# A change to a kernel

A Trainium2 kernel in raw Bass for eight cores. Each change is traced through the code before it is run; then its result is given, and at the end why.

## The inputs

The reference program's inputs, by name, type and shape, before any split over the cores:

~~~text
L0_attn_x: float32 [8, 512, 256]
L0_attn_norm_w: float32 [256]
L0_attn_norm_b: float32 [256]
L0_attn_in_w: float32 [256, 1024]
L0_attn_in_b: float32 [1024]
L0_attn_conv_w: float32 [512, 4]
L0_attn_conv_b: float32 [512]
L0_attn_bc_w: float32 [512, 32]
L0_attn_bc_b: float32 [32]
L0_attn_dtr_w: float32 [512, 16]
L0_attn_dtr_b: float32 [16]
L0_attn_dt_w: float32 [16, 512]
L0_attn_dt_b: float32 [512]
L0_attn_out_w: float32 [512, 256]
L0_attn_out_b: float32 [256]
L0_ffn_wqkv: float32 [2, 256, 1536]
L0_ffn_q_scale: float32 [2, 64]
L0_ffn_k_scale: float32 [2, 64]
L0_ffn_wo: float32 [2, 512, 256]
L0_ffn_ln_g: float32 [2, 256]
L0_ffn_ln_b: float32 [2, 256]
L0_ffn_w1: float32 [2, 256, 1364]
L0_ffn_b1: float32 [2, 1364]
L0_ffn_w2: float32 [2, 682, 256]
L0_ffn_b2: float32 [2, 256]
L1_attn_Wq: float32 [256, 1024]
L1_attn_Wk: float32 [256, 1024]
L1_attn_Wv: float32 [256, 1024]
L1_attn_Wf: float32 [256, 1024]
L1_attn_Wb: float32 [256, 16]
L1_attn_A_log: float32 [16]
L1_attn_dt_bias: float32 [1024]
L1_attn_Wg: float32 [256, 1024]
L1_attn_bg: float32 [1024]
L1_attn_Wo: float32 [1024, 256]
L1_attn_norm_w: float32 [64]
L1_ffn_W1: float32 [1024, 256]
L1_ffn_W2: float32 [256, 1024]
L1_ffn_ln_g: float32 [256]
L1_ffn_ln_b: float32 [256]
L1_ffn_router_W: float32 [128, 256]
L1_ffn_router_b: float32 [128]
L1_ffn_raw_U: float32 [128, 256]
L1_ffn_raw_V: float32 [128, 256]
L1_ffn_gamma: float32 [1, 1, 256]
~~~

## The kernel

This version passes the check below. Parts that the changes do not touch are left out, as marked.

~~~python
from contextlib import ExitStack
import numpy as np
import concourse.bass as bass
from concourse import mybir
F32 = mybir.dt.float32
BF16 = mybir.dt.bfloat16
ACT = mybir.ActivationFunctionType
ALU = mybir.AluOpType
AX = mybir.AxisListType.X
P = 128
CORES = 8
B, L, H = 1, 512, 256
NT = L // P
HC = H // P
LN_EPS = 1e-5
INNER, NS, CONV, DTR = 512, 16, 4, 16
IC = INNER // P
DEPTH, NH, DH, WIN = 2, 8, 64, 128
FI = NH * DH
FC = FI // P
HID = int(H * 4 * 2 / 3)
UC = -(-HID // P)
LAST = HID - (UC - 1) * P
QK_SCALE = 8.0
NORM_SCALE = 256.0
LH, LD = 16, 64
# ... lines 27 to 31 left out
    half = np.arange(0, DH, 2, dtype=np.float32)
# ... lines 33 to 38 left out
    scale = base[None, :] ** power[:, None]
    scale = np.concatenate([scale, scale], -1)
# ... lines 41 to 47 left out
    after = (i[None, :] > i[:, None]).astype(np.float32)
    gap = np.maximum(i[None, :] - 1 - i[:, None], 0)
    steps = np.broadcast_to(i[None, :], (P, P))
    tail = (P - 1 - i)[:, None]
# ... lines 52 to 62 left out
        self.banks, self.filled_sem, self.emptied_sem = banks, filled, emptied
        self.place, self.by, self.nth, count = {}, [], [], {}
        for i, (key, engine) in enumerate(products):
# ... lines 66 to 70 left out
    def bank(self, key):
        return self.banks[self.place[key] % len(self.banks)]
    def claim(self, pe, key):
        before = self.place[key] - len(self.banks)
        if before >= 0:
            pe.wait_ge(self.emptied_sem[self.by[before]], self.nth[before])
        return self.bank(key)
    def filled(self, eng, key):
        eng.wait_ge(self.filled_sem, self.place[key] + 1)
        return self.bank(key)
    def emptied(self, eng, key):
        i = self.place[key]
        eng.wait_ge(self.emptied_sem[self.by[i]], self.nth[i])
# ... lines 84 to 86 left out
        self.nc, self.next = nc, -(-nc.sbuf_base // self.ALIGN) * self.ALIGN
        self.home, self.free = {}, {}
# ... lines 89 to 94 left out
        at = self.next
# ... lines 96 to 100 left out
        for before, after in zip(homes, homes[1:]):
            assert self.home[before][1] == self.home[after][0], homes
        at = self.free.get(homes[0], self.home[homes[0]][0])
        self.free[homes[0]] = at + self.size(shape, dt)
# ... lines 105 to 117 left out
class Chain:
    def __init__(self, eng, sem):
        self.eng, self.sem, self.count = eng, sem, 0
    def __call__(self, instruction):
        self.count += 1
        instruction.then_inc(self.sem, 1)
        self.eng.wait_ge(self.sem, self.count)
def split3(ap, n):
# ... lines 126 to 140 stand in the diff
assert len(POINTS) == HALVES
# ... lines 142 to 168 stand in the diff
    out += [(("xb", f), "act") for f in range(IC)] + [(("z", f), "act") for f in range(IC)]
# ... lines 170 to 172 left out
def stage_one(nc, ctx, block, ps, mem, w, consts):
    def sb(name, shape, dt=F32):
        return mem.new("one_" + name, shape, dt)
    def sem(name):
        return ctx.enter_context(nc.semaphore("one_" + name))
    ident = sb("ident", [P, P])[:]
# ... lines 179 to 184 stand in the diff
    w2 = [sb(f"w2_{l}", [P, UC, H]) for l in range(DEPTH)]
    out_w = sb("out_w", [P, IC, H])
    col = sb("col", [P, 64])
    cols, at = {}, 0
    for name, n in (("norm_w", HC), ("norm_b", HC), ("in_b", 2 * IC), ("conv_b", IC), ("dt_b", IC),
                    ("ln_g", DEPTH * HC), ("ln_b", DEPTH * HC), ("b1", DEPTH * 2 * UC)):
        cols[name] = col[:, at:at + n]
# ... lines 192 to 197 left out
    rows_b = nc.dram_tensor("rows_b", [NS, L], F32).ap()
    zeros = sb("zeros", [1, P])
    zero_row = zeros[0:1, :]
    xf = sb("xf", [P, NT, H])
    xs = sb("xs", [P, NT, H])
    hT = sb("hT", [P, HC * (L + 1)])
    hT_write = hT[:, :].rearrange("p (c t) -> p c t", c=HC)[:, :, 0:L]
    qk = sb("qk", [P, 2, FI])
    vv = sb("vv", [P, 3, FI])
    qT = sb("qT", [P, PAIRS, P])
    kT = sb("kT", [P, 2, PAIRS, P])
    sm = sb("sm", [P, PAIRS, 2, 2 * P])
    zs = sm[:, 0:2, :, :].rearrange("p i h k -> p (i h) k")
# ... lines 211 to 222 stand in the diff
    var = sb("var", [P, NT])
    rstd = sb("rstd", [P, NT])
    ssq = sb("ssq", [P, 2, NH])
    rnorm = sb("rnorm", [P, 2, NH])
    nmax = sb("nmax", [P, PAIRS, 2])
    rsum = sb("rsum", [P, PAIRS, 2])
    xb = sb("xb", [P, IC, L + CONV - 1])
# ... lines 230 to 232 left out
    bcr = sb("bcr", [NS, 3, L])
# ... lines 234 to 239 left out
    decay = ps[:, DECAY_BANK:DECAY_BANK + 2, :]
    bcr_w = sb("bcr_w", [P, IC, 64 + DTR])
# ... lines 242 to 247 stand in the diff
    masks_ready = sem("masks_ready")
    rope_ready = sem("rope_ready")
    setup_chain = sem("setup_chain")
    FB = Banks(block_products(), [ps[:, i, :] for i in range(FFN_BANKS)], sem("blk_filled"),
               {"act": sem("blk_act_emptied"), "dve": sem("blk_dve_emptied")})
    MB = Banks(ssm_products(), [ps[:, i, :] for i in range(FFN_BANKS, 8)], sem("ssm_filled"),
# ... lines 254 to 257 left out
    shifted = [[sem(f"shifted_{l}_{t}") for t in range(NT)] for l in range(DEPTH)]
    x_again = sem("x_again")
    x_added = sem("x_added")
    dve_chain = sem("dve_chain")
    var_ready = sem("var_ready")
    rstd_ready = sem("rstd_ready")
    xn_ready = sem("xn_ready")
    zn_ready = sem("zn_ready")
    opening = {name: sem("opening_" + name) for name in ("var", "xn", "zn")}
    logs_ready = sem("logs_ready")
# ... lines 268 to 275 stand in the diff
    smax_ready = sem("smax_ready")
# ... lines 277 to 282 stand in the diff
    e_ready = sem("e_ready")
    sp_ready = sem("sp_ready")
    dt_ready = sem("dt_ready")
    b_stored = sem("b_stored")
# ... lines 287 to 292 left out
    y_added = sem("y_added")
    gated_ready = sem("gated_ready")
# ... lines 295 to 301 left out
    x_rows = w["L0_attn_x"].rearrange("b (t p) h -> b p t h", p=P)
# ... lines 303 to 314 left out
        for part in range(2):
# ... lines 316 to 339 left out
    def loads_done(eng, *groups):
        for group in groups:
            eng.wait_ge(loaded[group], 16 * len(loads[group]))
    def load_row(sp, n):
        if n >= 2:
            sp.wait_ge(bx_ready, 2 * (n - 1))
        sp.dma_start(brow[:, n % 2, :], rows_b[n].partition_broadcast(P)).then_inc(b_loaded[n % 2], 16)
    def rows_free(sp, point):
        j = HALF_AT.get(point)
        if j is not None and j % 2 and (j + 7) // 2 < NS:
            load_row(sp, (j + 7) // 2)
    def load_next(sp, group):
# ... lines 352 to 360 stand in the diff
        with nc.allow_non_contiguous_dma(reason="per-feature vectors as columns, once"):
            for group in ORDER:
# ... lines 363 to 411 stand in the diff
    def _(pe):
        def mm(out, lhsT, rhs, first, last):
            return pe.matmul(out, lhsT, rhs, start=first, stop=last)
        def close(product, banks):
            product.then_inc(banks.filled_sem, 1)
# ... lines 417 to 435 left out
        def ssm_rows():
            pe.wait_ge(xa_ready, IC)
            loads_done(pe, "ssm_rates")
            bank = MB.claim(pe, ("BCR",))
            for c in range(IC):
                last = mm(bank[0:64 + DTR, :], bcr_w[:, c, :], xa[:, c, :], c == 0, c == IC - 1)
            close(last, MB)
        def ssm_rates():
            MB.emptied(pe, ("BCR",))
            for c in range(IC):
                bank = MB.claim(pe, ("dt", c))
                close(mm(bank, dt_w[:, c * P:(c + 1) * P], bcr[:, 2, :], True, True), MB)
        def ssm_mean():
            bank = MB.claim(pe, ("mean",))
            pe.wait_ge(dt_ready, IC)
            for c in range(IC):
                last = mm(bank[0:NS, :], mean_w[:], dt[:, c, :], c == 0, c == IC - 1)
            close(last, MB)
# ... lines 454 to 464 left out
        def features(l, t):
            if l:
                FB.emptied(pe, ("down", l - 1, t))
            else:
                pe.wait_ge(opening["xn"], t + 1)
            rows = xf if l else xs
            turn(FB, ("hT", l, t), lambda c: rows[:, t, c * P:(c + 1) * P], HC)
        def project(l, t, names):
# ... lines 473 to 475 left out
            for name in names:
# ... lines 477 to 481 left out
                close(last, FB)
# ... lines 483 to 489 stand in the diff
            FB.emptied(pe, ("kT", l, t))
# ... lines 491 to 517 left out
        def turn_sums(l, t):
            bank = FB.claim(pe, ("rb", l, t))
            pe.wait_ge(rwide_ready, l * NT + t + 1)
            for j in range(FC):
                last = pe.transpose(bank[:, j * P:(j + 1) * P], rwide[:, j * P:(j + 1) * P], ident)
            close(last, FB)
# ... lines 524 to 536 left out
        def attend_out(l, t):
# ... lines 538 to 541 left out
            for c in range(FC):
                last = mm(bank[:, 0:H], oT[:, c, :], wo[l][:, c, :], c == 0, c == FC - 1)
            close(last, FB)
# ... lines 545 to 635 stand in the diff
            tables.hold(func)
            return nc.scalar.activation(out, src, func, **kw)
        def free(instruction, banks):
            instruction.then_inc(banks.emptied_sem["act"], 1)
# ... lines 640 to 675 left out
        def inverse_root(dst, src, needed, count, ready):
            act.wait_ge(needed, count)
            roots[0] += 1
            run(dst, src, ACT.Ln).then_inc(logs_ready, 1)
            act.wait_ge(logs_ready, roots[0])
            run(dst, dst, ACT.Exp, scale=-0.5).then_inc(ready, 1)
        def inverse_norms(g):
            act.wait_ge(ssq_ready, g + 1)
            roots[0] += 1
# ... lines 685 to 703 stand in the diff
                i = n * IC + c
                if i == 0:
                    act.wait_ge(dt_ready, IC)
# ... lines 707 to 709 left out
                run(decay[:, i % 2, :], dt[:, c, :], ACT.Exp, scale=-(n + 1.0)).then_inc(decay_ready, 1)
        def decays(point):
# ... lines 712 to 718 left out
        def features(l, t):
            src = FB.filled(act, ("hT", l, t))[:, 0:HC * P]
            free(run(hT_write[:, :, t * P:(t + 1) * P], split3(src, HC), ACT.Copy), FB)
        def square(l, t, i):
            g = l * NT + t
# ... lines 724 to 731 stand in the diff
        def turned_qk(l, t):
            for key, dst in ((("qT", l, t), qT[:]), (("kT", l, t), kT[:, (l * NT + t) % 2])):
                free(run(dst, split3(FB.filled(act, key), PAIRS), ACT.Copy), FB)
        def attention(l, t):
            g = l * NT + t
            lo = 0 if t else P
            def exps(p):
                act.wait_ge(smax_ready, g * PAIRS + p + 1)
# ... lines 740 to 746 left out
            def take(p):
                src = FB.filled(act, ("pT", l, t, p)).rearrange("p (h k q) -> p h k q", h=2, k=2)
# ... lines 749 to 784 stand in the diff
            for a in range(2):
# ... lines 786 to 795 left out
        def stage_two_decays():
# ... lines 797 to 802 stand in the diff
            run(later.decay_k[:], rate[:, 0:LH], ACT.Exp, scale=later.const("tail"))
            run(later.decay_all[:], rate[:, LH:], ACT.Exp, scale=float(P)).then_inc(later.prep["decays"], 1)
        def ffn_features(l, t):
            if t == 0:
                loads_done(act, f"ffn{l}")
# ... lines 808 to 826 stand in the diff
        for t in range(NT):
            features(0, t)
# ... lines 829 to 833 left out
        conv_silus()
# ... lines 835 to 870 stand in the diff
        norms = [0]
        def tt(out, a, b, op):
            return nc.vector.tensor_tensor(out, a, b, op)
        def norm_statistics(src, tiles, step, ready):
            cut = slice(tiles[0], tiles[-1] + 1)
# ... lines 876 to 882 left out
        def norm_rows(src, dst, tiles, signal):
            for t in tiles:
                nc.vector.tensor_scalar(dst[:, t, :], src[:, t, :], mv[:, t, 0:1], rstd[:, t:t + 1],
                                        ALU.subtract, ALU.mult).then_inc(signal, 1)
# ... lines 887 to 971 left out
            add_halves(1)
# ... lines 973 to 1010 stand in the diff
            FB.emptied(dve, ("rb", l, t))
            tt(oT[:], src, oT[:], ALU.mult).then_inc(FB.emptied_sem["dve"], 1)
# ... lines 1013 to 1020 left out
        def stage_two_biases():
            later.loads_done(dve, "setup")
            dve.memset(later.one[:], 1.0)
            dve.memset(later.tiny[:], 1e-5)
            nc.vector.tensor_scalar(later.dtb[:], later.dtb[:], -1.0, None, ALU.mult).then_inc(later.prep["biases"], 1)
        def add_rows(key, t):
            if key == ("wo", 0, 0):
# ... lines 1028 to 1059 stand in the diff
        prepare(dve.memset(pick3[:], 0.0))
        prepare(dve.memset(bc3[:], 0.0))
# ... lines 1062 to 1070 left out
        loads_done(dve, "window")
# ... lines 1072 to 1102 stand in the diff
            loads_done(pool, "rope")
            table = rope_table.rearrange("p (k t d) -> p k t d", k=4, t=NT)
            for l in range(DEPTH):
                for i in range(2):
# ... lines 1107 to 1110 left out
                    for t in range(NT):
# ... lines 1112 to 1123 stand in the diff
            pool.wait_ge(b_loaded[n % 2], 16 * (n // 2 + 1))
            if j - SLOTS >= 2:
                pool.wait_ge(y_added, j - SLOTS - 1)
# ... lines 1127 to 1129 left out
        def sums(j):
            n, half = divmod(j, 2)
# ... lines 1132 to 1151 left out
                inputs(j + SLOTS)
# ... lines 1153 to 1176 stand in the diff
            nc.gpsimd.tensor_tensor(y[:, c, :], y[:, c, :], xb[:, c, CONV - 1:], ALU.mult).then_inc(gated_ready, 1)
        pool.wait_ge(later.prep["unit_max"], 1)
# ... lines 1179 to 1185 stand in the diff
    before = Tensors()
    before.ident, before.xf, before.add_last, before.ssm_out, before.tables = ident, xf, add_last, ssm_out, tables
# ... lines 1188 to 1197 left out
    def scores(t):
        return [(("s", t, j), "dve") for j in range(LH // QUAD)]
# ... lines 1200 to 1225 left out
    def sem(name):
        return ctx.enter_context(nc.semaphore("two_" + name))
# ... lines 1228 to 1230 left out
    s.vt, s.rb = over(["w2_0"], ("vt", [P, KD]), ("rb", [P, NB]))
# ... lines 1232 to 1244 left out
    s.wo, = over(["vv", "qT"], ("wo", [P, KC, H]))
    s.w2t, s.beta, s.top, s.mass, s.kn, s.stat, s.mv, s.var, s.rstd = over(
        ["w1_1"], ("w2t", [P, FFC, H]), ("beta", [P, NT, LH]), ("top", [P, NT, TOPK]),
        ("mass", [P, 4, NT]), ("kn", [P, NT, LH]), ("stat", [P, NT, 6]), ("mv", [P, NT, 2]), ("var", [P, NT]),
        ("rstd", [P, NT]))
# ... lines 1250 to 1252 left out
    s.nT, = over(["qk"], ("nT", [P, HC, L]))
    s.qT, = over(["xa", "dt"], ("qT", [P, KC, L]))
# ... lines 1255 to 1257 left out
    s.kT, = over(["kT"], ("kT", [P, KC, P]))
# ... lines 1259 to 1265 left out
    s.og, s.oT = over(["two_wg"], ("og", [P, KC, P]), ("oT", [P, KC, P]))
# ... lines 1267 to 1288 left out
    for half in range(2):
        part = slice(half * LD, (half + 1) * LD)
# ... lines 1291 to 1296 left out
    def loads_done(eng, *groups):
        for group in groups:
            eng.wait_ge(s.loaded[group], 16 * len(s.loads[group]))
# ... lines 1300 to 1302 left out
    s.loads_done, s.const = loads_done, const
    return s
def stage_two(nc, ctx, block, ps, before, s, result):
    ident, xi, tables = before.ident, before.xf, before.tables
    wq, wk, wf, wg, wb, wo, w1t, w2t, router = s.wq, s.wk, s.wf, s.wg, s.wb, s.wo, s.w1t, s.w2t, s.router
    wv = [s.wv0, s.wv1]
    ubasis, uT, vbasis, rb, one, tiny, neghalf, col = s.ubasis, s.uT, s.vbasis, s.rb, s.one, s.tiny, s.neghalf, s.col
    decay_s, decay_q, decay_k, decay_all = s.decay_s, s.decay_q, s.decay_k, s.decay_all
    xn, zn, xT, nT, qT, big, beta, r = s.xn, s.zn, s.xT, s.nT, s.qT, s.big, s.beta, s.r
    top, mass, k, v, vt, sqs, kn, kT, qd, sm = s.top, s.mass, s.k, s.v, s.vt, s.sqs, s.kn, s.kT, s.qd, s.sm
    og, ogg, osq, state, oT, stat, mv, var, rstd = s.og, s.ogg, s.osq, s.state, s.oT, s.stat, s.mv, s.var, s.rstd
    loads_done, const = s.loads_done, s.const
# ... lines 1315 to 1320 left out
    def sem(name):
        return ctx.enter_context(nc.semaphore("two_" + name))
    BK = Banks(mixer_products(), [ps[:, (FFN_BANKS + i) % 8, :] for i in range(8)], sem("filled"),
# ... lines 1324 to 1326 left out
    var_ready = sem("var_ready")
    rstd_ready = sem("rstd_ready")
# ... lines 1329 to 1361 left out
        def mm(out, lhsT, rhs, first, last):
            return pe.matmul(out, lhsT, rhs, start=first, stop=last)
        def close(product):
            product.then_inc(BK.filled_sem, 1)
# ... lines 1366 to 1536 left out
        def run(out, src, func, **kw):
            tables.hold(func)
            return nc.scalar.activation(out, src, func, **kw)
# ... lines 1540 to 1587 left out
        run(alpha, alpha, ACT.Ln, bias=one[:]).then_inc(alpha_ready, 1)
# ... lines 1589 to 1614 left out
        chain = Chain(dve, dve_chain)
        def tt(out, a, b, op):
            return nc.vector.tensor_tensor(out, a, b, op)
# ... lines 1618 to 1704 left out
        nc.vector.tensor_scalar(wo[:], wo[:], col[:, 2 * HC:2 * HC + 1], None, ALU.mult).then_inc(s.prep["wo"], 1)
# ... lines 1706 to 1720 left out
        chain(nc.vector.scalar_tensor_tensor(out=kn[:], in0=kn[:], scalar=256.0, in1=beta[:],
                                             op0=ALU.mult, op1=ALU.mult))
# ... lines 1723 to 1747 left out
        def tt(out, a, b, op):
            return nc.gpsimd.tensor_tensor(out, a, b, op)
# ... lines 1750 to 1789 left out
def program(nc, aps, result):
    with ExitStack() as ctx:
        mem = Memory(nc)
        ps = ctx.enter_context(nc.psum_tensor("ps", [P, 8, 512], F32))
# ... lines 1794 to 1805 left out
    turned = {"L1_ffn_W1": "W1_turned", "L1_ffn_W2": "W2_turned", "L1_ffn_router_W": "router_turned"}
# ... lines 1807 to 1819 left out
~~~

## The check

Each version is built for the chip and then run in the instruction-level simulator with its race detector on. The run must end, and the outputs must be finite and agree with the reference within bounds. A version can fail by a data race, a semaphore race, a deadlock, NaN or inf, wrong values, a read of memory that it has not written, or a refusal by the build. The simulator fills memory that was never written with NaN and refuses most reads of bytes that still belong to an earlier tile. The race detector takes semaphore waits and drains, with what follows from them, as order. Queue order serves between TensorE's matmuls and transposes, except in the row-tile case below; on another engine it does not order a compute instruction's write after an earlier compute instruction's read, whatever the distance. It also counts as data races, when nothing orders them, two engines on one PSUM bank and 32-partition quadrant, reads included; two matmuls from different row tiles of one tiling mode into one bank and quadrant; and two Pool instructions in which different Q7 cores both read or both write the same 16 partitions, the cores being counted from each operand's start partition. A wait on an engine's compute instruction covers its earlier compute instructions. Most reads of SBUF or PSUM bytes last written under another tensor's name are refused, padding included.

## Change 1, to the kernel above

~~~diff
--- before.py
+++ after.py
@@ -126,15 +126,17 @@
     return ap.rearrange("p (a b) -> p a b", a=n)
 def spread(column, shape):
     return column.unsqueeze(2).to_broadcast(shape)
-ATT = [(l, t) for l in range(DEPTH) for t in range(NT)]
-PAIRS = FC
 FFN_BANKS = 4
 DECAY_BANK = 6
 POOL_GATES = 2
-EARLY = 1
-POINTS = [(0, 1, p) for p in "CD"] + [(0, t, p) for t in (2, 3) for p in "BCD"] \
-    + [("ffn", 0, p) for p in ("norm", 1, 3, 5, "down", "next")] + [("layer", 0), ("layer", 1)] \
-    + [(1, t, p) for t in range(NT) for p in "BCD"] + [("ffn", 1, p) for p in ("norm", 1, 3, 5)]
+ATT = [(l, t) for l in range(DEPTH) for t in range(NT)]
+TILES = DEPTH * NT
+PAIRS = FC
+HIDDEN_BANKS = UC // 2
+def behind(g):
+    return ATT[g - 2] if g >= 2 else None
+POINTS = [(0, 1, p) for p in "BCD"] + [ATT_AT + (p,) for ATT_AT in ((0, 2), (0, 3), (1, 0), (1, 1), (1, 2)) for p in "ABCD"] \
+    + [(1, 3, p) for p in "ABCDE"] + [("tail", i) for i in range(4)]
 HALF_AT = {point: j for j, point in enumerate(POINTS)}
 HALVES = 2 * NS
 SLOTS = 4
@@ -142,27 +144,24 @@
 def score_heads(p):
     return [4 * (p // 2) + 2 * i + p % 2 for i in range(2)]
 def block_products():
+    def hidden(l, t):
+        return [(("h", l, t, b), "dve") for b in range(HIDDEN_BANKS)]
     out = [(("hT", 0, t), "act") for t in range(NT)]
     out += [(("q", 0, 0), "dve"), (("k", 0, 0), "dve"), (("v", 0, 0), "act")]
-    for l in range(DEPTH):
-        out += [(("qT", l, 0), "act"), (("kT", l, 0), "act")]
-        for t in range(NT):
-            ahead = t + 1 < NT
-            out += [(("s", l, t, p), "act") for p in range(PAIRS)]
-            out += [(("q", l, t + 1), "dve"), (("k", l, t + 1), "dve"), (("v", l, t + 1), "act")] if ahead else []
-            out += [(("pT", l, t, p), "act") for p in range(PAIRS)] + [(("rb", l, t), "act"), (("oT", l, t), "dve")]
-            out += [(("qT", l, t + 1), "act"), (("kT", l, t + 1), "act")] if ahead else []
-            out += [(("wo", l, t), "dve")]
-        out += [(("nT", l, t), "act") for t in range(NT)]
-        for f in range(UC):
-            out += [(("gate", l, f), "act"), (("up", l, f), "dve")]
-        if l + 1 < DEPTH:
-            n = l + 1
-            out += [(("down", l, 0), "dve"), (("down", l, 1), "dve"), (("hT", n, 0), "act"), (("down", l, 2), "dve"),
-                    (("q", n, 0), "dve"), (("k", n, 0), "dve"), (("down", l, 3), "dve"), (("v", n, 0), "act"),
-                    (("hT", n, 1), "act"), (("hT", n, 2), "act"), (("hT", n, 3), "act")]
-        else:
-            out += [(("down", l, t), "dve") for t in range(NT)]
+    out += [(("qT", 0, 0), "act"), (("kT", 0, 0), "act")]
+    for g, (l, t) in enumerate(ATT):
+        ahead = ATT[g + 1] if g + 1 < TILES else None
+        out += [(("hT",) + ahead, "act")] if ahead and ahead[0] else []
+        out += [(("s", l, t, p), "act") for p in range(PAIRS)]
+        out += [(("q",) + ahead, "dve"), (("k",) + ahead, "dve"), (("v",) + ahead, "act")] if ahead else []
+        out += [(("pT", l, t, p), "act") for p in range(PAIRS)] + [(("rb", l, t), "act"), (("oT", l, t), "dve")]
+        out += hidden(*behind(g)) if behind(g) else []
+        out += [(("qT",) + ahead, "act"), (("kT",) + ahead, "act")] if ahead else []
+        out += [(("wo", l, t), "dve")]
+        out += [(("nT",) + ATT[g - 1], "act")] if g else []
+        out += [(("down",) + behind(g), "dve")] if behind(g) else []
+    out += hidden(1, 2) + [(("nT", 1, 3), "act"), (("down", 1, 2), "dve")] + hidden(1, 3) + [(("down", 1, 3), "dve")]
+    out += [(("ssm", t), "dve") for t in range(NT)]
     return out
 def ssm_products():
     out = [(("zT", c), "act") for c in range(HC)]
@@ -179,6 +178,7 @@
     window = sb("window", [P, 2 * P], BF16)
     ident_bf = sb("ident_bf", [P, P], BF16)
     in_w = sb("in_w", [P, HC, 2 * INNER])
+    gl = in_w[:, HC - 1, 2 * INNER - UC * P:].rearrange("p (f t) -> p f t", f=UC)
     wqkv = [sb(f"wqkv{l}", [P, HC, 3 * FI]) for l in range(DEPTH)]
     wo = [sb(f"wo{l}", [P, FC, H]) for l in range(DEPTH)]
     w1 = [sb(f"w1_{l}", [P, HC, 2 * HID]) for l in range(DEPTH)]
@@ -211,12 +211,11 @@
     scales = sm[:, 2, 0, 0:2 * DEPTH * DH].rearrange("p (i l d) -> p i l d", i=2, l=DEPTH)
     hid = sb("hid", [P, UC * L])
     pT = hid[:, 0:NH * 2 * P].rearrange("p (h k q) -> p h k q", h=NH, k=2)
-    u = hid[:, :].rearrange("p (f t) -> p f t", f=UC)
-    rwide = hid[:, NH * 2 * P:NH * 2 * P + FI]
+    u = hid[:, NH * 2 * P:NH * 2 * P + UC * P].rearrange("p (f t) -> p f t", f=UC)
+    nT = hid[:, NH * 2 * P + UC * P:].rearrange("p (c t) -> p c t", c=HC)
     rope_table = hid[:, 0:4 * NT * DH]
     window_table = hid[:, 4 * NT * DH:4 * NT * DH + 2 * P]
     sq = sb("scratch", [P, 2, L])
-    gl = sq
     oT = sb("oT", [P, FC, P])
     stat = sb("stat", [P, NT, 6])
     mv = sb("mv", [P, NT, 2])
@@ -242,6 +241,7 @@
     dt_w = sb("dt_w", [DTR, INNER])
     turned = sb("turned", [P, L])
     left = turned[0:NS, :]
+    rwide = turned
     later = stage_two_state(nc, ctx, mem, w, consts)
     tables = Tables(nc)
     memset_done = sem("memset_done")
@@ -268,8 +268,7 @@
     sq_ready = sem("sq_ready")
     ssq_ready = sem("ssq_ready")
     rnorm_ready = sem("rnorm_ready")
-    q_ready = sem("q_ready")
-    k_ready = sem("k_ready")
+    qk_ready = sem("qk_ready")
     sin_ready = sem("sin_ready")
     cos_ready = sem("cos_ready")
     sums_ready = sem("sums_ready")
@@ -277,6 +276,7 @@
     rinv_ready = sem("rinv_ready")
     rwide_ready = sem("rwide_ready")
     n_ready = sem("n_ready")
+    gelu_ready = sem("gelu_ready")
     conv_ready = sem("conv_ready")
     xa_ready = sem("xa_ready")
     pre_ready = sem("pre_ready")
@@ -352,9 +352,9 @@
         for dst, src in later.loads[group]:
             sp.dma_start(dst, src).then_inc(later.loaded[group], 16)
     def ssm_out(pe, t):
-        bank = FB.bank(("down", DEPTH - 1, t))
+        bank = FB.claim(pe, ("ssm", t))
         for c in range(IC):
-            last = pe.matmul(bank[:, 0:H], y[:, c, t * P:(t + 1) * P], out_w[:, c, :], start=False, stop=c == IC - 1)
+            last = pe.matmul(bank[:, 0:H], y[:, c, t * P:(t + 1) * P], out_w[:, c, :], start=c == 0, stop=c == IC - 1)
         last.then_inc(FB.filled_sem, 1)
     @block.sync
     def _(sp):
@@ -363,49 +363,42 @@
                 for dst, src in loads[group]:
                     sp.dma_start(dst, src).then_inc(loaded[group], 16)
             sp.wait_ge(memset_done, 1)
-            for l in range(DEPTH):
-                for t in range(NT):
-                    if (l, t) == (0, 0):
-                        MB.emptied(sp, ("mean",))
-                        sp.dma_start(rows_b, bcr[:, 0, :]).then_inc(b_stored, 16)
-                        sp.wait_ge(b_stored, 16)
-                        load_row(sp, 0)
-                        load_row(sp, 1)
-                    if (l, t) == (0, 1):
-                        load_row(sp, 2)
-                        load_row(sp, 3)
-                    rows_free(sp, (l, t, "B"))
-                    rows_free(sp, (l, t, "C"))
-                    if t < NT - 1:
-                        rows_free(sp, (l, t, "D"))
-                    FB.emptied(sp, ("wo", l, t))
-                    sp.dma_start(xs[:, t, 0:P], xf[:, t, 0:P]).then_inc(shifted[l][t], 16)
-                    sp.dma_start(xs[1:P, t, P:H], xf[0:P - 1, t, P:H]).then_inc(shifted[l][t], 16)
-                    before = xf[P - 1:P, t - 1, P:H] if t else zero_row
-                    sp.dma_start(xs[0:1, t, P:H], before).then_inc(shifted[l][t], 16)
-                    if t == NT - 1:
-                        rows_free(sp, (l, t, "D"))
-                    if (l, t) == (0, NT - 1):
-                        FB.filled(sp, ("v", 0, NT - 1))
-                        MB.filled(sp, ("dt", IC - 1))
-                        load_next(sp, "queries")
-                        for point in ("norm", 1, 3, 5, "down", "next"):
-                            rows_free(sp, ("ffn", 0, point))
-                        FB.filled(sp, ("down", 0, NT - 1))
-                        load_next(sp, "hidden")
-                        load_next(sp, "setup")
-                        for half in range(2):
-                            rows_free(sp, ("layer", half))
-                    if (l, t) == (1, NT - 2):
-                        FB.filled(sp, ("v", 1, NT - 1))
-                        load_next(sp, "keys")
-                        FB.emptied(sp, ("k", 1, NT - 1))
-                        load_next(sp, "decay_gates")
-            for point in ("norm", 1, 3, 5):
-                rows_free(sp, ("ffn", 1, point))
+            for g, (l, t) in enumerate(ATT):
+                if g == 0:
+                    MB.emptied(sp, ("mean",))
+                    sp.dma_start(rows_b, bcr[:, 0, :]).then_inc(b_stored, 16)
+                    sp.wait_ge(b_stored, 16)
+                    load_row(sp, 0)
+                    load_row(sp, 1)
+                if g == 1:
+                    load_row(sp, 2)
+                    load_row(sp, 3)
+                if g == 3:
+                    FB.filled(sp, ("v", 0, NT - 1))
+                    MB.filled(sp, ("dt", IC - 1))
+                    load_next(sp, "queries")
+                if g == 6:
+                    FB.filled(sp, ("down", 0, NT - 1))
+                    load_next(sp, "setup")
+                    load_next(sp, "hidden")
+                if g == 7:
+                    FB.filled(sp, ("v", 1, NT - 1))
+                    load_next(sp, "keys")
+                    FB.emptied(sp, ("k", 1, NT - 1))
+                    load_next(sp, "decay_gates")
+                for part in "ABC":
+                    rows_free(sp, (l, t, part))
+                FB.emptied(sp, ("wo", l, t))
+                sp.dma_start(xs[:, t, 0:P], xf[:, t, 0:P]).then_inc(shifted[l][t], 16)
+                sp.dma_start(xs[1:P, t, P:H], xf[0:P - 1, t, P:H]).then_inc(shifted[l][t], 16)
+                before = xf[P - 1:P, t - 1, P:H] if t else zero_row
+                sp.dma_start(xs[0:1, t, P:H], before).then_inc(shifted[l][t], 16)
+                rows_free(sp, (l, t, "D"))
             load_next(sp, "values_gates")
-            FB.filled(sp, ("nT", DEPTH - 1, NT - 1))
-            sp.dma_start(xs[:], x_rows[0]).then_inc(x_again, 16)
+            FB.filled(sp, ("nT", 1, NT - 2))
+            sp.dma_start(xs[:, 0:NT - 1], x_rows[0][:, 0:NT - 1]).then_inc(x_again, 16)
+            FB.filled(sp, ("nT", 1, NT - 1))
+            sp.dma_start(xs[:, NT - 1], x_rows[0][:, NT - 1]).then_inc(x_again, 16)
             FB.filled(sp, ("down", 1, NT - 1))
             load_next(sp, "down")
     @block.tensor
@@ -483,7 +476,7 @@
         def turn_qk(l, t):
             g = l * NT + t
             for i, name in enumerate(("qT", "kT")):
-                pe.wait_ge(k_ready if i else q_ready, g + 1)
+                pe.wait_ge(qk_ready, g + 1)
                 turn(FB, (name, l, t), lambda p: qk[:, i, p * P:(p + 1) * P], PAIRS)
         def scores(l, t):
             g = l * NT + t
@@ -545,91 +538,77 @@
         def ffn_in(l, t):
             pe.wait_ge(n_ready, l * NT + t + 1)
             turn(FB, ("nT", l, t), lambda c: xs[:, t, c * P:(c + 1) * P], HC)
-        def ffn_hidden(l, f, tokens=slice(0, L)):
-            if f == 0 and tokens.start == 0:
+        def ffn_hidden(l, t):
+            if t == 0:
                 loads_done(pe, f"ffn{l}")
-            m = P if f < UC - 1 else LAST
-            for name, at in (("gate", HID), ("up", 0)):
-                key = (name, l, f)
-                bank = FB.bank(key) if tokens.start else FB.claim(pe, key)
-                for c in range(HC):
-                    last = mm(bank[0:m, tokens], w1[l][:, c, at + f * P:at + f * P + m], hT_write[:, c, tokens],
-                              c == 0, c == HC - 1)
-                if tokens.stop == L:
-                    close(last, FB)
+            FB.emptied(pe, ("nT", l, t))
+            for b in range(HIDDEN_BANKS):
+                bank = FB.claim(pe, ("h", l, t, b)).rearrange("p (s i t) -> p s i t", s=2, i=2)
+                for i in range(2):
+                    f = 2 * b + i
+                    m = P if f < UC - 1 else LAST
+                    for side, at in enumerate((HID, 0)):
+                        for c in range(HC):
+                            last = mm(bank[0:m, side, i, :], w1[l][:, c, at + f * P:at + f * P + m], nT[:, c, :],
+                                      c == 0, c == HC - 1)
+                close(last, FB)
         def ffn_down(l, t):
-            if (l, t) == (DEPTH - 1, 0):
-                loads_done(pe, "ssm_out")
             bank = FB.claim(pe, ("down", l, t))
             for f in range(UC):
                 m = P if f < UC - 1 else LAST + 1 + l
-                if t == 0:
-                    FB.emptied(pe, ("up", l, f))
-                last = mm(bank[:, 0:H], u[0:m, f, t * P:(t + 1) * P], w2[l][0:m, f, :], f == 0,
-                          l + 1 < DEPTH and f == UC - 1)
-            if l + 1 < DEPTH:
-                close(last, FB)
+                if f % 2 == 0:
+                    FB.emptied(pe, ("h", l, t, f // 2))
+                last = mm(bank[:, 0:H], u[0:m, f, :], w2[l][0:m, f, :], f == 0, f == UC - 1)
+            close(last, FB)
         loads_done(pe, "ident")
         for t in range(NT):
             features(0, t)
         ssm_inputs()
         project(0, 0, "qkv")
         ssm_project("z", IC)
-        for l in range(DEPTH):
-            turn_qk(l, 0)
-            if l == 0:
-                ssm_rows()
-            for t in range(NT):
-                scores(l, t)
-                if (l, t) == (0, 0):
-                    ssm_rates()
-                if t + 1 < NT:
-                    project(l, t + 1, "qkv")
-                ssm_row((l, t, "B"))
-                turn_p(l, t)
-                if (l, t) == (0, 0):
-                    ssm_mean()
-                turn_sums(l, t)
-                attend(l, t)
-                ssm_row((l, t, "C"))
-                if t + 1 < NT:
-                    turn_qk(l, t + 1)
-                attend_out(l, t)
-                ssm_row((l, t, "D"))
-            for t in range(NT - 1):
-                ffn_in(l, t)
-            ssm_row(("ffn", l, "norm"))
-            FB.emptied(pe, ("nT", l, NT - 2))
-            for f in range(EARLY):
-                ffn_hidden(l, f, slice(0, L - P))
-            ffn_in(l, NT - 1)
-            FB.emptied(pe, ("nT", l, NT - 1))
-            for f in range(EARLY):
-                ffn_hidden(l, f, slice(L - P, L))
-            for f in range(EARLY, UC):
-                ffn_hidden(l, f)
-                ssm_row(("ffn", l, f))
-            if l + 1 < DEPTH:
-                n = l + 1
-                ffn_down(l, 0)
-                ssm_row(("ffn", l, "down"))
-                ffn_down(l, 1)
-                features(n, 0)
-                ssm_row(("ffn", l, "next"))
-                ffn_down(l, 2)
-                project(n, 0, "qk")
-                ffn_down(l, 3)
-                project(n, 0, "v")
-                ssm_row(("layer", 0))
-                for t in range(1, NT):
-                    features(n, t)
-                ssm_row(("layer", 1))
-            else:
-                for t in range(NT):
-                    ffn_down(l, t)
-                pe.wait_ge(gated_ready, IC)
-                for t in range(NT - 2):
-                    ssm_out(pe, t)
+        turn_qk(0, 0)
+        ssm_rows()
+        for g, (l, t) in enumerate(ATT):
+            ahead = ATT[g + 1] if g + 1 < TILES else None
+            if ahead and ahead[0]:
+                features(*ahead)
+            scores(l, t)
+            if g == 0:
+                ssm_rates()
+            ssm_row((l, t, "A"))
+            if ahead:
+                project(*ahead, "qkv")
+            ssm_row((l, t, "B"))
+            turn_p(l, t)
+            if g == 0:
+                ssm_mean()
+            turn_sums(l, t)
+            attend(l, t)
+            ssm_row((l, t, "C"))
+            if behind(g):
+                ffn_hidden(*behind(g))
+            if ahead:
+                turn_qk(*ahead)
+            attend_out(l, t)
+            ssm_row((l, t, "D"))
+            if g:
+                ffn_in(*ATT[g - 1])
+            if behind(g):
+                ffn_down(*behind(g))
+        ssm_row((1, 3, "E"))
+        ffn_hidden(1, 2)
+        ffn_in(1, 3)
+        ssm_row(("tail", 0))
+        ffn_down(1, 2)
+        ffn_hidden(1, 3)
+        ssm_row(("tail", 1))
+        loads_done(pe, "ssm_out")
+        ffn_down(1, 3)
+        ssm_row(("tail", 2))
+        ssm_row(("tail", 3))
+        pe.wait_ge(gated_ready, IC)
+        for t in range(NT - 2):
+            ssm_out(pe, t)
     @block.scalar
     def _(act):
         def run(out, src, func, **kw):
@@ -685,19 +664,10 @@
             run(rnorm[:], ssq[:], ACT.Ln, scale=NORM_SCALE * NORM_SCALE).then_inc(logs_ready, 1)
             act.wait_ge(logs_ready, roots[0])
             run(rnorm[:], rnorm[:], ACT.Exp, scale=-0.5).then_inc(rnorm_ready, 1)
-        def scale_queries(l, t):
-            g = l * NT + t
-            FB.emptied(act, ("q", l, t))
-            act.wait_ge(rnorm_ready, g + 1)
-            for h in range(NH):
-                rows = qk[:, 0, h * DH:(h + 1) * DH]
-                last = run(rows, rows, ACT.Copy, scale=rnorm[:, 0, h:h + 1])
-            last.then_inc(q_ready, 1)
         norms = [0]
-        def inverse_deviations(tiles):
+        def inverse_deviation(l, t):
             norms[0] += 1
-            cut = slice(tiles[0], tiles[-1] + 1)
-            inverse_root(rstd[:, cut], var[:, cut], var_ready, norms[0], rstd_ready)
+            inverse_root(rstd[:, t:t + 1], var[:, t:t + 1], var_ready, norms[0], rstd_ready)
         def write_decays(j):
             n, half = divmod(j, 2)
             for c in (2 * half, 2 * half + 1):
@@ -724,8 +694,6 @@
             bank = FB.filled(act, ("qk"[i], l, t))
             if g:
                 act.wait_ge(ssq_ready, g)
-            if t == 0 and l and i == 0:
-                FB.emptied(act, ("up", l - 1, UC - 1))
             run(sq[:, i, :], bank, ACT.Square).then_inc(sq_ready, 1)
         def values(l, t):
             free(run(vv[:, (l * NT + t) % 3, :], FB.filled(act, ("v", l, t)), ACT.Copy), FB)
@@ -749,36 +717,41 @@
                 k = 0 if t else 1
                 first, last = score_heads(p)
                 free(run(pT[:, first:last + 1:2, k:2, :], src[:, :, k:2, :], ACT.Copy), FB)
+            ahead = ATT[g + 1] if g + 1 < TILES else None
+            if ahead and ahead[0]:
+                features(*ahead)
             for p in range(PAIRS):
                 exps(p)
-                if p == 1:
-                    decays((l, t, "A"))
-            if (l, t) == (0, 0):
+            if g == 0:
                 rates()
-            if t + 1 < NT:
-                square(l, t + 1, 0)
-                square(l, t + 1, 1)
-                values(l, t + 1)
-            decays((l, t, "B"))
+            if ahead:
+                square(*ahead, 0)
+                square(*ahead, 1)
+                values(*ahead)
+            decays((l, t, "A"))
+            if g:
+                inverse_deviation(*ATT[g - 1])
             take(0)
             take(1)
             widen_sums(g)
             take(2)
             take(3)
-            if t + 1 < NT:
+            if ahead:
                 inverse_norms(g + 1)
-                scale_queries(l, t + 1)
-            else:
-                inverse_deviations(range(NT - 1))
+            decays((l, t, "B"))
             src = FB.filled(act, ("rb", l, t))
             if g:
                 FB.filled(act, ("wo",) + ATT[g - 1])
             free(run(oT[:], split3(src, FC), ACT.Copy), FB)
+            if behind(g):
+                ffn_gates(*behind(g))
+            if ahead:
+                turned_qk(*ahead)
+            if g:
+                ffn_features(*ATT[g - 1])
             decays((l, t, "C"))
-            if t + 1 < NT:
-                turned_qk(l, t + 1)
             decays((l, t, "D"))
-            if (l, t) == (1, 0):
+            if g == 6:
                 stage_two_norms()
         def widen_sums(g):
             act.wait_ge(rinv_ready, g + 1)
@@ -797,6 +770,8 @@
             act.wait_ge(later.prep["rates"], 1)
             rate = later.rate
             for h in range(LH):
+                if h == LH - UC:
+                    FB.emptied(act, ("h", 1, 3, HIDDEN_BANKS - 1))
                 run(later.decay_s[:, h, :], later.const("gap"), ACT.Exp, scale=rate[:, h:h + 1])
             for j in range(LH // 2):
                 run(later.decay_q[:, j, :], later.const("steps"), ACT.Exp, scale=rate[:, LH + j:LH + j + 1])
@@ -808,19 +783,18 @@
             src = FB.filled(act, ("nT", l, t))
             for c in range(HC):
                 at = l * HC + c
-                last = run(hT_write[:, c, t * P:(t + 1) * P], src[:, c * P:(c + 1) * P], ACT.Identity,
+                last = run(nT[:, c, :], src[:, c * P:(c + 1) * P], ACT.Identity,
                            scale=cols["ln_g"][:, at:at + 1], bias=cols["ln_b"][:, at:at + 1])
             free(last, FB)
-        def ffn_gates(l):
+        def ffn_gates(l, t):
+            g = l * NT + t
+            if g:
+                FB.emptied(act, ("h",) + ATT[g - 1] + (HIDDEN_BANKS - 1,))
             for f in range(UC):
                 m = P if f < UC - 1 else LAST
                 at = (2 * l + 1) * UC + f
-                src = FB.filled(act, ("gate", l, f))
-                if f >= 2:
-                    FB.emptied(act, ("up", l, f - 2))
-                free(run(gl[0:m, f % 2, :], src[0:m, :], ACT.Gelu, bias=cols["b1"][0:m, at:at + 1]), FB)
-                if f % 2 == 0 and f:
-                    decays(("ffn", l, f - 1))
+                src = FB.filled(act, ("h", l, t, f // 2)).rearrange("p (s i t) -> p s i t", s=2, i=2)
+                run(gl[0:m, f, :], src[0:m, 0, f % 2, :], ACT.Gelu, bias=cols["b1"][0:m, at:at + 1]).then_inc(gelu_ready, 1)
         tables.hold(ACT.Exp)
         act.wait_ge(memset_done, 1)
         inverse_root(rstd[:], var[:], opening["var"], 1, rstd_ready)
@@ -835,36 +809,19 @@
         gate_silus()
         tables.hold(ACT.Exp)
         inverse_norms(0)
-        scale_queries(0, 0)
         turned_qk(0, 0)
         ssm_rows()
-        for l in range(DEPTH):
-            for t in range(NT):
-                attention(l, t)
-            for t in range(NT - 1):
-                ffn_features(l, t)
-            decays(("ffn", l, "norm"))
-            inverse_deviations([NT - 1])
-            ffn_features(l, NT - 1)
-            ffn_gates(l)
-            decays(("ffn", l, UC - 1))
-            if l + 1 == DEPTH:
-                stage_two_decays()
-            if l + 1 < DEPTH:
-                n = l + 1
-                features(n, 0)
-                decays(("ffn", l, "down"))
-                square(n, 0, 0)
-                decays(("ffn", l, "next"))
-                square(n, 0, 1)
-                values(n, 0)
-                inverse_norms(n * NT)
-                scale_queries(n, 0)
-                for t in range(1, NT):
-                    features(n, t)
-                decays(("layer", 0))
-                turned_qk(n, 0)
-                decays(("layer", 1))
+        for l, t in ATT:
+            attention(l, t)
+        inverse_deviation(1, 3)
+        decays((1, 3, "E"))
+        ffn_gates(1, 2)
+        ffn_features(1, 3)
+        decays(("tail", 0))
+        ffn_gates(1, 3)
+        decays(("tail", 1))
+        decays(("tail", 2))
+        stage_two_decays()
     @block.vector
     def _(dve):
         chain = Chain(dve, dve_chain)
@@ -973,38 +930,39 @@
         def attention(l, t):
             g = l * NT + t
             lo = 0 if t else P
+            ahead = ATT[g + 1] if g + 1 < TILES else None
             for p in range(PAIRS):
                 bank = split3(FB.filled(dve, ("s", l, t, p)), 2)
                 nc.vector.tensor_reduce(nmax[:, p, :], bank[:, :, lo:], AX, ALU.max, negate=True)\
                     .then_inc(smax_ready, 1)
-                if p == 1:
-                    scans((l, t, "A"))
-            scans((l, t, "B"))
-            if (l, t) == (0, 0):
+            scans((l, t, "A"))
+            if g:
+                norm_starts(*ATT[g - 1])
+            if g == 0:
                 rate_inputs()
             FB.emptied(dve, ("s", l, t, PAIRS - 1))
             nc.vector.reciprocal(rsum[:], rsum[:]).then_inc(rinv_ready, 1)
-            if (l, t) == (0, 0):
+            if g == 0:
                 clip_rates()
-            if t + 1 < NT:
-                rotate(l, t + 1)
-            if t < NT - 1:
-                scans((l, t, "C"))
-                if (l, t) == (0, 0):
-                    split_rows()
-                normalize_out(l, t)
-                scans((l, t, "D"))
-                add_rows(("wo", l, t), t)
-            else:
-                early = norm_starts(l, range(NT - 1))
-                scans((l, t, "C"))
-                norm_ends(early)
-                normalize_out(l, t)
-                add_rows(("wo", l, t), t)
-                scans((l, t, "D"))
-                scans(("ffn", l, "norm"))
-                norm_ends(norm_starts(l, range(NT - 1, NT)))
-            if (l, t) == (1, 0):
+            if ahead:
+                rotate(*ahead)
+            if g == 0:
+                split_rows()
+            scans((l, t, "B"))
+            if g:
+                norm_ends(*ATT[g - 1])
+            normalize_out(l, t)
+            if behind(g):
+                hidden(*behind(g), 0)
+            scans((l, t, "C"))
+            if behind(g):
+                hidden(*behind(g), 1)
+                hidden(*behind(g), 2)
+            add_rows(("wo", l, t), t)
+            scans((l, t, "D"))
+            if behind(g):
+                add_rows(("down",) + behind(g), behind(g)[1])
+            if g == 6:
                 stage_two_rates()
         def normalize_out(l, t):
             src = split3(FB.filled(dve, ("oT", l, t)), FC)
@@ -1028,32 +986,31 @@
                 dve.wait_ge(xf_ready, 1)
             tt(xf[:, t, :], xf[:, t, :], FB.filled(dve, key)[:, 0:H], ALU.add)\
                 .then_inc(FB.emptied_sem["dve"], 1)
-        def norm_starts(l, tiles):
-            for t in tiles:
-                dve.wait_ge(shifted[l][t], 16 * 3)
-            norm_statistics(xs, tiles, chain, var_ready)
-            norms[0] += 1
-            return tiles, 2 + norms[0]
-        def norm_ends(begun):
-            tiles, count = begun
-            dve.wait_ge(rstd_ready, count)
-            norm_rows(xs, xs, tiles, n_ready)
-        def hidden(l, f):
-            m = P if f < UC - 1 else LAST
-            at = 2 * l * UC + f
-            if f == 0:
+        def norm_starts(l, t):
+            dve.wait_ge(shifted[l][t], 16 * 3)
+            norm_statistics(xs, [t], chain, var_ready)
+        def norm_ends(l, t):
+            dve.wait_ge(rstd_ready, 3 + l * NT + t)
+            norm_rows(xs, xs, [t], n_ready)
+        def hidden(l, t, b):
+            if (t, b) == (0, 0):
                 loads_done(dve, f"ffn{l}")
-            bank = FB.filled(dve, ("up", l, f))
-            FB.emptied(dve, ("gate", l, f))
-            nc.vector.scalar_tensor_tensor(
-                out=u[0:m, f, :], in0=bank[0:m, :], scalar=cols["b1"][0:m, at:at + 1],
-                in1=gl[0:m, f % 2, :], op0=ALU.add, op1=ALU.mult).then_inc(FB.emptied_sem["dve"], 1)
+            bank = FB.filled(dve, ("h", l, t, b)).rearrange("p (s i t) -> p s i t", s=2, i=2)
+            dve.wait_ge(gelu_ready, (l * NT + t) * UC + 2 * (b + 1))
+            for i in range(2):
+                f = 2 * b + i
+                m = P if f < UC - 1 else LAST
+                at = 2 * l * UC + f
+                last = nc.vector.scalar_tensor_tensor(
+                    out=u[0:m, f, :], in0=bank[0:m, 1, i, :], scalar=cols["b1"][0:m, at:at + 1],
+                    in1=gl[0:m, f, :], op0=ALU.add, op1=ALU.mult)
+            last.then_inc(FB.emptied_sem["dve"], 1)
         dve.memset(xb[:, :, 0:CONV - 1], 0.0)
         dve.memset(hT[:, L:L + 1], 0.0)
         dve.memset(zeros[:], 0.0)
         for part in range(2):
             dve.memset(bcr_w[:, :, 32 * part + NS:32 * (part + 1)], 0.0)
-        dve.memset(hid[32:64, (UC - 1) * L:UC * L], 1.0)
+        dve.memset(u[32:64, UC - 1, :], 1.0)
         dve.memset(one[:], 1.0)
         dve.memset(mean_w[:], 1.0 / INNER).then_inc(memset_done, 1)
         prepare = Chain(dve, setup_chain)
@@ -1072,31 +1029,31 @@
         nc.vector.tensor_copy(window[:], window_table).then_inc(masks_ready, 1)
         dve.wait_ge(rope_ready, 1)
         rotate(0, 0)
-        for l in range(DEPTH):
-            for t in range(NT):
-                attention(l, t)
-            for f in range(UC):
-                hidden(l, f)
-                scans(("ffn", l, f))
-            if l == 0:
-                add_rows(("down", l, 0), 0)
-                scans(("ffn", l, "down"))
-                add_rows(("down", l, 1), 1)
-                scans(("ffn", l, "next"))
-                add_rows(("down", l, 2), 2)
-                rotate(1, 0)
-                add_rows(("down", l, 3), 3)
-                scans(("layer", 0))
-                scans(("layer", 1))
-            else:
-                dve.wait_ge(x_again, 16)
-                tt(xf[:], xf[:], xs[:], ALU.add).then_inc(x_added, 1)
-                dve.wait_ge(x_added, 1)
-                dve.wait_ge(y_added, HALVES - 2)
-                for c in range(POOL_GATES, IC):
-                    MB.emptied(dve, ("z", c))
-                    tt(y[:, c, :], y[:, c, :], xb[:, c, CONV - 1:], ALU.mult).then_inc(gated_ready, 1)
-                stage_two_biases()
+        for l, t in ATT:
+            attention(l, t)
+        norm_starts(1, 3)
+        scans((1, 3, "E"))
+        norm_ends(1, 3)
+        for b in range(HIDDEN_BANKS):
+            hidden(1, 2, b)
+        scans(("tail", 0))
+        add_rows(("down", 1, 2), 2)
+        for b in range(HIDDEN_BANKS):
+            hidden(1, 3, b)
+        scans(("tail", 1))
+        dve.wait_ge(x_again, 32)
+        tt(xf[:, 0:NT - 1], xf[:, 0:NT - 1], xs[:, 0:NT - 1], ALU.add).then_inc(x_added, 1)
+        add_rows(("down", 1, 3), 3)
+        scans(("tail", 2))
+        FB.emptied(dve, ("down", 1, 3))
+        tt(xf[:, NT - 1], xf[:, NT - 1], xs[:, NT - 1], ALU.add).then_inc(x_added, 1)
+        scans(("tail", 3))
+        dve.wait_ge(x_added, 2)
+        dve.wait_ge(y_added, HALVES - 2)
+        for c in range(POOL_GATES, IC):
+            MB.emptied(dve, ("z", c))
+            tt(y[:, c, :], y[:, c, :], xb[:, c, CONV - 1:], ALU.mult).then_inc(gated_ready, 1)
+        stage_two_biases()
     @block.gpsimd
     def _(pool):
         def rope_rows():
@@ -1112,12 +1069,13 @@
                         last = nc.gpsimd.tensor_tensor(split3(rope[:, l, 2 * i + 1, t], 2),
                                                        split3(table[:, 2 * i + 1, t], 2), flip, ALU.mult)
             last.then_inc(rope_ready, 1)
-        def scale_keys(l, t):
+        def scale_qk(l, t):
             g = l * NT + t
             FB.emptied(pool, ("k", l, t))
             pool.wait_ge(rnorm_ready, g + 1)
-            rows = qk[:, 1, :].rearrange("p (h d) -> p h d", h=NH)
-            nc.gpsimd.tensor_tensor(rows, rows, spread(rnorm[:, 1, :], [P, NH, DH]), ALU.mult).then_inc(k_ready, 1)
+            rows = qk[:].rearrange("p i (h d) -> p (i h) d", h=NH)
+            factors = spread(rnorm[:].rearrange("p i h -> p (i h)"), [P, 2 * NH, DH])
+            nc.gpsimd.tensor_tensor(rows, rows, factors, ALU.mult).then_inc(qk_ready, 1)
         def inputs(j):
             n, half = divmod(j, 2)
             slot = 2 * (j % SLOTS)
@@ -1153,24 +1111,15 @@
         pool.wait_ge(opening["xn"], NT)
         nc.gpsimd.tensor_copy(xf[:], xs[:]).then_inc(xf_ready, 1)
         rope_rows()
-        scale_keys(0, 0)
-        for l in range(DEPTH):
-            for t in range(NT):
-                for part in "AB":
-                    rows((l, t, part))
-                if t + 1 < NT:
-                    scale_keys(l, t + 1)
-                for part in "CD":
-                    rows((l, t, part))
-            rows(("ffn", l, "norm"))
-            for f in range(UC):
-                rows(("ffn", l, f))
-            rows(("ffn", l, "down"))
-            rows(("ffn", l, "next"))
-            if l + 1 < DEPTH:
-                scale_keys(l + 1, 0)
-                for half in range(2):
-                    rows(("layer", half))
+        scale_qk(0, 0)
+        for g, (l, t) in enumerate(ATT):
+            rows((l, t, "A"))
+            if g + 1 < TILES:
+                scale_qk(*ATT[g + 1])
+            for part in "BCDE":
+                rows((l, t, part))
+        for i in range(4):
+            rows(("tail", i))
         pool.wait_ge(y_added, HALVES - 2)
         for c in range(POOL_GATES):
             MB.emptied(pool, ("z", c))
@@ -1179,7 +1128,7 @@
         nc.gpsimd.tensor_tensor(later.unit[:, 0:2], later.unit[:, 2:4], later.neghalf[:, 0:2], ALU.pow)\
             .then_inc(later.prep["unit_roots"], 1)
     def add_last(dve, t):
-        key = ("down", DEPTH - 1, t)
+        key = ("ssm", t)
         nc.vector.tensor_tensor(xf[:, t, :], xf[:, t, :], FB.filled(dve, key)[:, 0:H], ALU.add)\
             .then_inc(FB.emptied_sem["dve"], 1)
         FB.emptied(dve, key)
~~~

### Trace

1. The hunks in order.
   - Constants: new `TILES`, `HIDDEN_BANKS` = 3, `behind`, and `POINTS`.
   - `block_products`: new bank order, with `h`, per-tile `nT`, `down` and `ssm`.
   - `gl` moves into `in_w`. `u` and `nT` are cut from `hid`. `rwide` moves from `hid` to `turned`.
   - Semaphores: `qk_ready` replaces two, and `gelu_ready` is added.
   - `ssm_out` claims its own bank.
   - SP: loads and shifts run over eight tiles, and `x_again` comes as two DMAs.
   - PE: the FFN runs per tile, two tiles behind.
   - ACT: `scale_queries` is removed, the gates run per tile, and `decay_s` gets a wait.
   - DVE: per-tile norms, `hidden` per bank, a new tail.
   - Pool: `scale_qk` scales both halves.

2. Sizes. `HID` = 682, so `UC` = 6 and `LAST` = 42. `hid` has 3072 columns: `pT` takes 0 to 2047, `u` 2048 to 2815, `nT` 2816 to 3071 (256 = 2·128). The rope and window tables end at 1280, clear of `u`. `dve.memset(u[32:64, UC-1, :], 1.0)` sets rows 42 and 43; `hidden` overwrites only rows below 42, so `LAST + 1 + l` reads 43 or 44 written rows. These fit.

3. `POINTS`: 3 + 5·4 + 5 + 4 = 32 = `HALVES`. The last loading point is j = 23, (1, 3, "A"), which loads row (23 + 7)//2 = 15. SP calls `rows_free` for A to D of every tile, so all rows are loaded.

4. Ring order. At a middle tile PE emits hT of a layer-1 successor, then s, q k v, pT, rb, oT, h0 to h2, qT, kT, wo, nT, down, as `block_products` lists them. DVE releases q, k, oT, h0, h1, h2, wo, down. ACT releases hT, s, v, pT, rb, qT, kT, nT. The count before `ssm` is 9 + 88 + 35 + 4 + 18 + 7 + 6 + 9 = 176, so `ssm` t sits in bank t. The old last `down` products began at 172, also bank 0. The `emptied` counts agree with the release order.

5. Can two engines read one `h` bank together? ACT increments `gelu_ready` once per f. DVE waits for `(l * NT + t) * UC + 2 * (b + 1)`: for (0,0), bank 0 that is 2, both gelus of that bank. The bank returns to PE only on DVE's increment. Within the bank, four column groups run one after another, each starting with `c == 0`. The Trainium skill's PSUM page says that such a start clears bits and not data, so finished groups survive.

6. `gl` in `in_w`: columns 1024 + 256 = 1280 onward. The projections that read `in_w` end before ACT's gate silus, which precede `ffn_gates(0, 0)`. Reuse waits for the previous tile's last `h` bank. If `decay_s` is laid over `in_w`, head 10 begins at 1280, where `if h == LH - UC` waits for the last reader. The home itself is in an omitted line.

7. Residual and shift. At g, if t is not 0, the DMA reads the last row of tile g − 1. The `down` of g − 1 is added at g + 1, after `norm_starts` waited `shifted` for tile g at 48, so the shift reads the earlier value. `features(1, t)` runs at g = 3 + t and waits for `down` (0, t), made at g = 2 + t. `x_again` is waited only at 32, its full total for two DMAs.

8. `scale_qk`: [P, 16, 64] times a broadcast [P, 16], in SBUF and in place, legal for Pool. It waits for `k` emptied and for `rnorm_ready`. The next `rnorm` write comes after ACT took qT, which PE made after `qk_ready`. Ordered.

9. Can the scans deadlock? PE's claim of `wo` needs h1 emptied (four places back), and DVE runs `hidden(.., 1)` after `scans(C)`. ACT runs `decays(C)` after `ffn_features`, which needs nT, emitted after `wo`. If `decays(j)` wrote half j itself, this would be a cycle, and the missing call for ("tail", 3) would starve the last scan. If it writes half j + 1, both close. The body is left out. Seven omitted lines leave room for the lead, and the two facts fit it together, so this stays an open risk, not a finding.

10. `rwide = turned`. Who else uses these bytes? A printed line says `left = turned[0:NS, :]`, so `left` is rows 0 to 15 of the same [P, 512] tensor. `rwide` used to lie in `hid`, separate from both.
   - ACT at g = 0: after `take(1)`, `widen_sums(0)` waits `rinv_ready` and writes `rwide`. PE's `turn_sums` waits `rwide_ready` and reads all of `rwide` into the `rb` bank.
   - DVE at g = 0: `reciprocal(...).then_inc(rinv_ready, 1)`, then `clip_rates()`, `rotate(*ahead)`, `split_rows()`.

   The DVE increment releases ACT, and DVE goes on without a printed wait. Its first printed wait that covers the `rb` path is in `normalize_out`: `FB.filled(dve, ("oT", l, t))` and `FB.emptied(dve, ("rb", l, t))`, after both calls.

11. Does DVE touch `turned` in that stretch? The bodies of `rotate` and `split_rows` are left out. The names point there: `left` is a remainder over `NS` rows, as splitting `bcr` into three parts for `bc3` would use, and a [P, 512] `turned` beside `sin_ready`, `cos_ready` and `sums_ready` suits the turned half of the rotation. Both would be DVE scratch. If either is so, DVE writes these bytes while ACT writes or PE reads them. The `rotate` case would recur at each g with a tile ahead; the `split_rows` case is confined to g = 0.

12. Could another edge order it? `rotate(0, 1)` needs q and k of (0, 1), which PE emits before `turn_p` and `turn_sums`. Neither implies that `rwide` was written or read. In the other direction, ACT's wait on `rinv_ready` covers only DVE work before the reciprocal. No printed semaphore separates them. The Trainium skill's overview states that the engines run in parallel and synchronize only through semaphores, so program position gives nothing here.

13. Weighing. Bank order, sizes, shift timing and norm scaling close. Two places rest on omitted bodies: the lead of `decays`, which the schedule favours, and the use of `turned` by DVE, where the alias with `left` is printed and a wait is absent from the printed path. The second is the likelier fault, and at g = 0 it would come long before the tail. The forecast is a data race on `turned` between ACT's `rwide` write or PE's read and DVE's scratch writes, with deadlock next.

Verdict before the run: it fails with a data race (chance of passing: 21 in 100).

### Result

The version failed with a data race.

~~~text
RaceCondition: Single-core race (core 0)
WRITE(one_turned_100) without proper synchronization with prior op READ(one_turned_100) which is PE instruction #85, but this WRITE is only synchronized with PE instructions through #84.
Prior Instruction I-450 :  PE Matmult wait:S[one_rwide_ready]>=1 out=[dt.float32@ps_set:[[4096, 128], [1, 128]]] in=[dt.float32@one_ident_50_set:[[128, 128], [1, 128]], dt.float32@one_turned_100_set:[[512, 128], [1, 128]]] start_tensor_calc=True stop_tensor_calc=True is_transpose=True tile_size=(128, 128) tile_position=(0, 0) 
Current Instruction I-2525 : DVE TensorTensor wait:S[one_dve_chain]>=1 out=[dt.float32@one_turned_100_set:[[512, 16], [1, 512]]] in=[dt.float32@one_bcr_93_set+512:[[1536, 16], [1, 512]], dt.bfloat16@one_bc3_94_set:[[1024, 16], [1, 512]]] op=AluOpType.subtract  update:S[one_dve_chain]++1
~~~

## Trying a fix

Steps 10 and 11 found it: I-2525 is likely `split_rows` writing `left`, 16 rows of `one_turned_100`, and PE #85 is `turn_sums` reading `rwide`. DVE's waits reach only #84. Columns 0 to 511 of `in_w` end the alias `rwide = turned`, also for any other user of `turned`.

~~~diff
--- before.py
+++ after.py
@@ -242,5 +242,5 @@
     turned = sb("turned", [P, L])
     left = turned[0:NS, :]
-    rwide = turned
+    rwide = in_w[:, 0, 0:FI]
     later = stage_two_state(nc, ctx, mem, w, consts)
     tables = Tables(nc)
~~~

ACT writes `rwide` only after its gate silus took the last `z` product, so PE has finished with `in_w`. Each rewrite follows ACT's wait for the previous `rb`. `gl` starts at column 1280, clear of 511. The new risk is a stage-two tensor over `in_w` filled early; the wait at head 10 suggests that it is `decay_s`, which ACT writes after the last `rb`. A later fault in the left-out scans may still show. Chance of passing: 70 in 100.

The patched version passed the check.

The run confirms that the overlap between `rwide` and `left` was the fault and that no second one lay behind it; the patched version was not run on a chip. The patch cures it by separating the bytes, adds no wait and gives up no overlap of work. That `decay_s` lies over `in_w` and that the gate silus take the last `z` product rest on left-out lines; no race was reported there.

## Why change 1 failed

The rule is that another engine's read must be covered by a wait before the bytes are rewritten. It comes from the check's text and from the Trainium skill's overview. In the kernel before the change `rwide` lay in `hid` and `left` in `turned`, so the two never met. A chip could be harmed too: the subtract could replace sums before PE reads them, or ACT's write could replace `left` (not run).

The trace in hindsight. The forecast was right and the cause is the real one. Step 10 decided it, by setting `rwide = turned` beside `left = turned[0:NS, :]` and following DVE past `rinv_ready` without a wait on the `rb` path. One sentence of step 12 is too wide: "No printed semaphore separates them" does not hold for all of `rotate`. `block_products` puts pT 1 four places after q, so PE's claim of that bank waits for DVE's release of q, and ACT's `take(1)` waits for pT 1 before `widen_sums`. That orders the part of `rotate` up to the release of q before ACT's write. It does not cover `split_rows`, which comes after `rotate`, so the forecast stands.

Step 11 was a guess from names, since the bodies of `rotate` and `split_rows` are left out. The message bears out the write to `left`. It says nothing of `rotate`, and the patched version does not test that guess, because it takes `rwide` out of `turned` altogether. Step 9 rested on the omitted body of `decays`. The patched version has the same decay calls and did not deadlock, so that doubt closes. The doubt in step 6 about the home of `decay_s` also met no fault there.

To carry over. When a change moves a scratch tensor onto another buffer, list every existing view of that buffer. For each access through an old view and each access to the new tensor on another engine, where at least one of the two writes, find the wait, direct or through other engines, that orders them.
